# A change to a kernel

A Trainium2 kernel in Tile for eight cores. Each change is traced through the code before it is run; then its result is given, and at the end why.

## The inputs

From the reference program:

~~~python
kernel_name = 'mk_adj_ffn_d1_adj_r2_81d2a6'
~~~

The reference program's inputs, by name, type and shape, before any split over the cores:

~~~text
x: bfloat16 [2048, 512]
adj: bfloat16 [2048, 2048]
L0_gnn_W_q: bfloat16 [512, 512]
L0_gnn_b_q: bfloat16 [512]
L0_gnn_W_k: bfloat16 [512, 512]
L0_gnn_b_k: bfloat16 [512]
L0_gnn_W_v: bfloat16 [512, 512]
L0_gnn_b_v: bfloat16 [512]
L0_ffn_Wr: bfloat16 [512, 8]
L0_ffn_Wg_s: bfloat16 [512, 1024]
L0_ffn_Wu_s: bfloat16 [512, 1024]
L0_ffn_Wd_s: bfloat16 [1024, 512]
L0_ffn_Wg: bfloat16 [8, 512, 1024]
L0_ffn_Wu: bfloat16 [8, 512, 1024]
L0_ffn_Wd: bfloat16 [8, 1024, 512]
~~~

## The kernel

This version passes the check below.

~~~python
import concourse.bass as bass
from concourse import mybir
from concourse.masks import make_identity
BF = mybir.dt.bfloat16
F32 = mybir.dt.float32
U32 = mybir.dt.uint32
I32 = mybir.dt.int32
ET = mybir.EngineType
ALU = mybir.AluOpType
AF = mybir.ActivationFunctionType
AX = mybir.AxisListType
GROUPS = [list(range(8))]
C = 128
PAY = 4 * C + 16
NEG = 10000.0
def input_shard_spec():
    return {
        "x": (("core_a", "core_b", "hbm"), None),
        "adj": (("core_a", "core_b", "hbm"), None),
    }
def gather(tc, out, src):
    with tc.collective(replica_groups=GROUPS, shared_outs=[out], sems=1) as cc:
        (recv,) = cc.sems
        inc = cc.remote_dma_broadcast_einops(out, src, remote_sem=recv, repeat="R p f -> S p R f")
        cc.wait_inc(recv, inc, acquire=[out])
def gather_each(tc, pairs):
    with tc.collective(replica_groups=GROUPS, shared_outs=[o for o, _ in pairs], sems=len(pairs)) as cc:
        incs = [cc.remote_dma_broadcast_einops(o, i, remote_sem=r, repeat="R p f -> S p R f") for (o, i), r in zip(pairs, cc.sems)]
        for (o, _), r, n in zip(pairs, cc.sems, incs):
            cc.wait_inc(r, n, acquire=[o])
def alltoall(tc, out, src):
    with tc.collective(replica_groups=GROUPS, shared_outs=[out], sems=1) as cc:
        (recv,) = cc.sems
        inc = cc.remote_dma_broadcast_einops(out, src, remote_sem=recv, rearrange="R p S f -> S p R f")
        cc.wait_inc(recv, inc, acquire=[out])
def kernel(tc, ins, outs):
    nc = tc.nc
    x, adj = ins["x"], ins["adj"]
    out = outs[0]
    pid = nc.sync.partition_id()
    with tc.sbuf_pool(name="sb", bufs=1) as sb, tc.sbuf_pool(name="wk", bufs=2) as wk, \
            tc.psum_pool(name="ps", bufs=8) as psp:
        def ps(shape, dt=F32):
            return psp.tile(shape, dt, name="ps", tag="mm")
        xs = sb.tile([128, 2, 512], BF, name="xs")
        xv = x[:, :].rearrange("(n p) d -> p n d", p=128)
        nc.sync.dma_start(out=xs[:, 0], in_=xv[:, 0])
        nc.scalar.dma_start(out=xs[:, 1], in_=xv[:, 1])
        wq = sb.tile([128, 4, 512], BF, name="wq", tag="wq")
        wkk = sb.tile([128, 4, 512], BF, name="wkk", tag="wkk")
        for b in range(2):
            nc.sync.dma_start(out=wq[:, 2 * b:2 * b + 2], in_=ins["L0_gnn_W_q"][:, :].rearrange("(n p) d -> p n d", p=128)[:, 2 * b:2 * b + 2])
            nc.scalar.dma_start(out=wkk[:, 2 * b:2 * b + 2], in_=ins["L0_gnn_W_k"][:, :].rearrange("(n p) d -> p n d", p=128)[:, 2 * b:2 * b + 2])
        av = adj[:, :].rearrange("(n p) d -> p n d", p=128)
        adjs = sb.tile([128, 2, 2048], BF, name="adjs", tag="adjs")
        bq = sb.tile([128, 4], BF, name="bq")
        bk = sb.tile([128, 4], BF, name="bk")
        bvb = sb.tile([128, 512], BF, name="bvb")
        wr = sb.tile([128, 4, 8], BF, name="wr")
        wv = sb.tile([128, 4, 512], BF, name="wv")
        nc.scalar.dma_start(out=bq[:], in_=ins["L0_gnn_b_q"][:].rearrange("(n p) -> p n", p=128))
        nc.scalar.dma_start(out=bk[:], in_=ins["L0_gnn_b_k"][:].rearrange("(n p) -> p n", p=128))
        nc.sync.dma_start(out=adjs[:, 0], in_=av[:, 0])
        dummy = sb.tile([128, 512], BF, name="dummy")
        nc.vector.memset(dummy[:], 0.0)
        ident = sb.tile([128, 128], BF, name="ident")
        make_identity(nc, ident[:])
        mhalf = sb.tile([128, 1], F32, name="mhalf")
        nc.gpsimd.memset(mhalf[:], -0.5)
        ebase = sb.tile([128, 8], F32, name="ebase")
        nc.gpsimd.memset(ebase[:], 2.718281828459045)
        ltri = sb.tile([128, 128], BF, name="ltri")
        nc.gpsimd.memset(ltri[:], 1.0)
        nc.gpsimd.affine_select(out=ltri[:], in_=ltri[:], pattern=[[1, 128]], compare_op=ALU.is_gt, fill=0.0, base=0, channel_multiplier=-1)
        iota8 = sb.tile([128, 8], F32, name="iota8")
        nc.gpsimd.iota(iota8[:], pattern=[[1, 8]], base=0, channel_multiplier=0, allow_small_or_imprecise_dtypes=True)
        iota1 = sb.tile([128, C], BF, name="iota1")
        nc.gpsimd.iota(iota1[:], pattern=[[1, C]], base=1, channel_multiplier=0, allow_small_or_imprecise_dtypes=True)
        ones = sb.tile([128, 128], BF, name="ones")
        nc.vector.memset(ones[:], 1.0)
        sge = [sb.tile([128, 4, C], BF, name="sge%d" % k) for k in range(3)]
        upe = [sb.tile([128, 4, C], BF, name="upe%d" % k) for k in range(3)]
        def layernorm_stats(src, nm):
            st = sb.tile([128, 6], F32, name="st" + nm)
            mv = sb.tile([128, 2], F32, name="mv" + nm)
            rs = sb.tile([128, 1], F32, name="rs" + nm)
            nc.vector.bn_stats(out=st[:], in_=src)
            nc.vector.bn_aggr(out=mv[:], in_=st[:])
            nc.gpsimd.tensor_scalar(out=rs[:], in0=mv[:, 1:2], scalar1=1e-5, scalar2=None, op0=ALU.add)
            nc.gpsimd.tensor_tensor(out=rs[:], in0=rs[:], in1=mhalf[:], op=ALU.pow)
            return mv, rs
        def layernorm_apply(src, dst, mv, rs):
            nc.vector.tensor_scalar(out=dst, in0=src, scalar1=mv[:, 0:1], scalar2=rs[:], op0=ALU.subtract, op1=ALU.mult)
        def layernorm(src, dst, nm):
            layernorm_apply(src, dst, *layernorm_stats(src, nm))
        def transpose_tile(src, dst, copy):
            pt = ps([128, 4, 128], BF)
            for c in range(4):
                nc.tensor.transpose(pt[:, c], src[:, 128 * c:128 * c + 128], ident[:])
            return copy(out=dst, in_=pt[:])
        def after(inst, dep):
            tc.add_manual_dep(inst.ins, dep.ins.name, mybir.DependencyInfo(mybir.DependencyClass.Sync, mybir.DependencyReason.DATA), reason="order")
        def follow(inst, dep):
            tc.add_manual_dep(inst.ins, dep.ins.name, mybir.DependencyInfo(mybir.DependencyClass.NoSync, mybir.DependencyReason.DATA), reason="order")
        def warm(n):
            for _ in range(n):
                p = ps([128, 512])
                nc.tensor.matmul(p[:], lhsT=dummy[:, 0:128], rhs=dummy[:], start=True, stop=True)
        xn = sb.tile([128, 2, 512], BF, name="xn")
        xnt = sb.tile([128, 2, 4, 128], BF, name="xnt")
        xnt_all = [sb.tile([128, 8, 4, 128], BF, name="xnt_all%d" % j, tag="xa%d" % j) for j in range(2)]
        xn_all = sb.tile([128, 8, 2, 512], BF, name="xn_all", tag="big")
        m = sb.tile([128, 4, 512], BF, name="m", tag="m")
        pm4 = [ps([128, 512]) for _ in range(4)]
        def fold(o):
            for c in range(4):
                mm = nc.tensor.matmul(pm4[c][:], lhsT=wq[:, o, 128 * c:128 * c + 128], rhs=wkk[:, o], start=o == 0, stop=o == 3)
            return mm
        with tc.manual_schedule(engines={ET.PE, ET.DVE, ET.Pool}), tc.collective(replica_groups=GROUPS, shared_outs=[t[:] for t in xnt_all] + [xn_all[:]], sems=3) as cc:
            sems = cc.sems
            warm(9)
            lns = [layernorm_stats(xs[:, j], "a%d" % j) for j in range(2)]
            for j in range(2):
                layernorm_apply(xs[:, j], xn[:, j], *lns[j])
            transpose_tile(xn[:, 0], xnt[:, 0], nc.vector.tensor_copy)
            first = fold(0)
            done = transpose_tile(xn[:, 1], xnt[:, 1], nc.vector.tensor_copy)
            for o in range(1, 4):
                fold(o)
            incs = [cc.remote_dma_broadcast_einops(xnt_all[j][:].rearrange("p r c t -> p r (c t)"), xnt[:, j].rearrange("p c t -> p (c t)"), remote_sem=sems[j], repeat="R p f -> S p R f") for j in range(2)]
            for j in range(2):
                cc.wait_inc(sems[j], incs[j], acquire=[xnt_all[j][:]])
            inc = cc.remote_dma_broadcast_einops(xn_all[:].rearrange("p r c t -> p r (c t)"), xn[:].rearrange("p c t -> p (c t)"), remote_sem=sems[2], repeat="R p f -> S p R f")
            cc.wait_inc(sems[2], inc, acquire=[xn_all[:]])
        for t in sge + upe:
            follow(nc.vector.memset(t[:], 0.0), done)
        for c in range(4):
            (nc.scalar.copy if c % 2 == 0 else nc.vector.tensor_copy)(out=m[:, c], in_=pm4[c][:])
        after(nc.sync.dma_start(out=adjs[:, 1], in_=av[:, 1]), first)
        KS = -1.0 / (512.0 ** 0.5) / NEG
        vps = ps([128, 8])
        for c in range(4):
            for o in range(4):
                nc.tensor.matmul(vps[:, c:c + 1], lhsT=wkk[:, o, 128 * c:128 * c + 128], rhs=bq[:, o:o + 1], start=o == 0, stop=o == 3)
        for c in range(4):
            for o in range(4):
                nc.tensor.matmul(vps[:, 4 + c:5 + c], lhsT=wq[:, o, 128 * c:128 * c + 128], rhs=bk[:, o:o + 1], start=o == 0, stop=o == 3)
        gb = sb.tile([128, 4], F32, name="gb")
        wc = sb.tile([128, 4], BF, name="wc")
        nc.vector.tensor_copy(out=gb[:], in_=vps[:, 0:4])
        nc.vector.tensor_copy(out=wc[:], in_=vps[:, 4:8])
        gt = sb.tile([128, 4, 2, 128], BF, name="gt")
        for c in range(4):
            p = ps([128, 2, 128])
            for k in range(4):
                nc.tensor.matmul(p[:], lhsT=m[:, k, 128 * c:128 * c + 128], rhs=xnt[:, :, k], start=k == 0, stop=k == 3)
            nc.vector.tensor_scalar(out=gt[:, c], in0=p[:], scalar1=gb[:, c:c + 1], scalar2=KS, op0=ALU.add, op1=ALU.mult)
        bqb = sb.tile([128, 4, 128], BF, name="bqb")
        bqc = nc.vector.tensor_copy(out=bqb[:], in_=bq[:].unsqueeze(2).to_broadcast((128, 4, 128)))
        follow(bqc, done)
        cps = ps([128, 2])
        for i in range(2):
            for c in range(4):
                nc.tensor.matmul(cps[:, i:i + 1], lhsT=xnt[:, i, c], rhs=wc[:, c:c + 1], start=c == 0, stop=False)
            for c in range(4):
                nc.tensor.matmul(cps[:, i:i + 1], lhsT=bqb[:, c], rhs=bk[:, c:c + 1], start=False, stop=c == 3)
        cb = sb.tile([128, 2], F32, name="cb")
        nc.vector.tensor_scalar(out=cb[:], in0=cps[:], scalar1=KS, scalar2=None, op0=ALU.mult)
        x1 = sb.tile([128, 2, 512], F32, name="x1")
        h = sb.tile([128, 2, 512], BF, name="h")
        ht = sb.tile([128, 2, 4, 128], BF, name="ht")
        wvt = sb.tile([128, 4, 512], BF, name="wvt")
        S = [{}, {}]
        gate = None
        adjv = adjs[:].rearrange("p i (r j t) -> p i j r t", r=8, j=2)
        def scores(i):
            nonlocal gate
            zt = sb.tile([128, 4, 512], BF, name="zt%d" % i, tag="zp%d" % i)
            u = sb.tile([128, 4, 512], BF, name="u%d" % i, tag="u%d" % i)
            mm4 = sb.tile([128, 4], F32, name="mm4%d" % i)
            mn = sb.tile([128, 1], F32, name="mn%d" % i)
            def least(q):
                nc.vector.tensor_tensor_reduce(out=u[:, q], in0=u[:, q], in1=zt[:, q], scale=1.0, scalar=3e38, op0=ALU.add, op1=ALU.min, accum_out=mm4[:, q:q + 1])
            for q in range(4):
                j, g = q // 2, q % 2
                p = ps([128, 4, 128])
                for c in range(4):
                    mm = nc.tensor.matmul(p[:], lhsT=gt[:, c, i], rhs=xnt_all[j][:, 4 * g:4 * g + 4, c, :], start=c == 0, stop=c == 3)
                nc.scalar.activation(out=zt[:, q], in_=p[:].rearrange("p a b -> p (a b)"), func=AF.Identity, bias=cb[:, i:i + 1])
                tv = u[:, q].rearrange("p (a b) -> p a b", a=4)
                nc.vector.tensor_tensor(out=tv, in0=zt[:, q].rearrange("p (a b) -> p a b", a=4), in1=adjv[:, i, j, 4 * g:4 * g + 4], op=ALU.mult)
                if q > 0:
                    least(q - 1)
                nc.vector.tensor_scalar(out=zt[:, q], in0=u[:, q], scalar1=0.0, scalar2=None, op0=ALU.is_equal)
            least(3)
            nc.vector.tensor_reduce(out=mn[:], in_=mm4[:], axis=AX.X, op=ALU.min)
            nc.vector.tensor_scalar(out=mn[:], in0=mn[:], scalar1=NEG, scalar2=None, op0=ALU.mult)
            gate = mm
            S[i].update(u=u, mn=mn)
        def exps(i):
            u, mn = S[i]["u"], S[i]["mn"]
            pe = sb.tile([128, 16, 128], BF, name="pe%d" % i, tag="zp%d" % i)
            ss2 = sb.tile([128, 2], F32, name="ss2%d" % i)
            rsum = sb.tile([128, 1], F32, name="rsum%d" % i)
            at = sb.tile([128, 16, 128], BF, name="at%d" % i, tag="at%d" % i)
            for b in range(2):
                nc.scalar.activation(out=pe[:, 8 * b:8 * b + 8].rearrange("p a b -> p (a b)"), in_=u[:, 2 * b:2 * b + 2].rearrange("p a b -> p (a b)"), func=AF.Exp, bias=mn[:], scale=-NEG, accum_out=ss2[:, b:b + 1])
            S[i].update(at=at, rsum=rsum, pe=pe, ss2=ss2)
        def flip(i, g, copy):
            pt = ps([128, 4, 128], BF)
            for k in range(4):
                nc.tensor.transpose(pt[:, k], S[i]["pe"][:, 4 * g + k], ident[:])
            copy(out=S[i]["at"][:, 4 * g:4 * g + 4], in_=pt[:])
        def sums(i):
            ss2, rsum = S[i]["ss2"], S[i]["rsum"]
            nc.vector.tensor_tensor(out=rsum[:], in0=ss2[:, 0:1], in1=ss2[:, 1:2], op=ALU.add)
            nc.vector.reciprocal(out=rsum[:], in_=rsum[:])
        def mix(i):
            at = S[i]["at"]
            ptt = sb.tile([128, 4, 128], BF, name="ptt%d" % i)
            p = ps([128, 4, 128])
            for c in range(4):
                for k in range(16):
                    nc.tensor.matmul(p[:, c], lhsT=xn_all[:, k % 8, k // 8, 128 * c:128 * c + 128], rhs=at[:, k], start=k == 0, stop=k == 15)
            (nc.vector.tensor_copy if i == 0 else nc.scalar.copy)(out=ptt[:], in_=p[:])
            S[i].update(ptt=ptt)
        def project(i):
            ptt = S[i]["ptt"]
            p = ps([128, 512])
            for c in range(4):
                nc.tensor.matmul(p[:], lhsT=ptt[:, c], rhs=wvt[:, c], start=c == 0, stop=c == 3)
            S[i].update(o=p)
        def residual(i):
            p = S[i]["o"]
            o1 = sb.tile([128, 512], F32, name="o1%d" % i, tag="o1")
            nc.vector.scalar_tensor_tensor(out=o1[:], in0=p[:], scalar=S[i]["rsum"][:], in1=bvb[:], op0=ALU.mult, op1=ALU.add)
            nc.vector.scalar_tensor_tensor(out=x1[:, i], in0=o1[:], scalar=0.0, in1=xs[:, i], op0=ALU.max, op1=ALU.add)
            layernorm(x1[:, i], h[:, i], "b%d" % i)
        def logits(i):
            n = str(i)
            transpose_tile(h[:, i], ht[:, i], nc.vector.tensor_copy)
            lps = ps([128, 8])
            for c in range(4):
                nc.tensor.matmul(lps[:], lhsT=ht[:, i, c], rhs=wr[:, c], start=c == 0, stop=c == 3)
            lg = sb.tile([128, 8], F32, name="lg" + n)
            nc.vector.tensor_copy(out=lg[:], in_=lps[:])
            top = sb.tile([128, 8], F32, name="top" + n)
            idx = sb.tile([128, 8], U32, name="idx" + n)
            idf = sb.tile([128, 2], F32, name="idf" + n)
            oh1 = sb.tile([128, 8], F32, name="oh1" + n)
            oh2 = sb.tile([128, 8], F32, name="oh2" + n)
            sel = sb.tile([128, 8], BF, name="sel" + n)
            nc.vector.max_with_indices(top[:], idx[:], lg[:])
            nc.vector.tensor_copy(out=idf[:], in_=idx[:, 0:2])
            nc.vector.tensor_scalar(out=oh1[:], in0=iota8[:], scalar1=idf[:, 0:1], scalar2=None, op0=ALU.is_equal)
            nc.vector.tensor_scalar(out=oh2[:], in0=iota8[:], scalar1=idf[:, 1:2], scalar2=None, op0=ALU.is_equal)
            nc.vector.tensor_tensor(out=sel[:], in0=oh1[:], in1=oh2[:], op=ALU.add)
            S[i].update(top=top, oh1=oh1, oh2=oh2, sel=sel)
        def places(i):
            n = str(i)
            sel = S[i]["sel"]
            pps = ps([128, 16])
            nc.tensor.matmul(pps[:, 0:8], lhsT=ltri[:], rhs=sel[:], start=True, stop=True)
            nc.tensor.matmul(pps[:, 8:16], lhsT=ones[:], rhs=sel[:], start=True, stop=True)
            pmi = sb.tile([128, 8], BF, name="pm" + n)
            nc.vector.scalar_tensor_tensor(out=pmi[:], in0=pps[:, 0:8], scalar=1.0, in1=sel[:], op0=ALU.add, op1=ALU.mult)
            d = sb.tile([128, 8, C], BF, name="dsp" + n)
            for g in range(2):
                nc.vector.tensor_tensor(out=d[:, 4 * g:4 * g + 4], in0=iota1[:].unsqueeze(1).to_broadcast((128, 4, C)), in1=pmi[:, 4 * g:4 * g + 4].unsqueeze(2).to_broadcast((128, 4, C)), op=ALU.is_equal)
            xd = sb.tile([128, 8, PAY], BF, name="xd" + n, tag="xd")
            nc.vector.memset(xd[:, :, 4 * C:], 0.0)
            nc.vector.tensor_copy(out=xd[:, :, 4 * C:4 * C + 1], in_=pps[:, 8:16].unsqueeze(2))
            S[i].update(d=d, xd=xd)
        def dispatch(i):
            n = str(i)
            d, xd = S[i]["d"], S[i]["xd"]
            for g in range(2):
                for c in range(4):
                    p = ps([128, 4, C])
                    nc.tensor.matmul(p[:], lhsT=h[:, i, 128 * c:128 * c + 128], rhs=d[:, 4 * g:4 * g + 4], start=True, stop=True)
                    (nc.vector.tensor_copy if i == 1 and c % 2 == 1 else nc.scalar.copy)(out=xd[:, 4 * g:4 * g + 4, C * c:C * c + C], in_=p[:])
            xr = sb.tile([128, 8, PAY], BF, name="xr" + n)
            alltoall(tc, xr[:], xd[:])
            S[i].update(xr=xr)
        def weights(i):
            n = str(i)
            top, oh1, oh2 = S[i]["top"], S[i]["oh1"], S[i]["oh2"]
            sm = sb.tile([128, 1], F32, name="sm" + n)
            es = sb.tile([128, 8], F32, name="es" + n)
            w1 = sb.tile([128, 1], F32, name="w1" + n)
            w2 = sb.tile([128, 1], F32, name="w2" + n)
            w = sb.tile([128, 8], F32, name="wf" + n)
            nc.gpsimd.tensor_scalar(out=es[:], in0=top[:], scalar1=top[:, 0:1], scalar2=None, op0=ALU.subtract)
            nc.gpsimd.tensor_tensor(out=es[:], in0=ebase[:], in1=es[:], op=ALU.pow)
            yield
            nc.vector.tensor_reduce(out=sm[:], in_=es[:], axis=AX.X, op=ALU.add)
            nc.vector.reciprocal(out=sm[:], in_=sm[:])
            nc.vector.scalar_tensor_tensor(out=w1[:], in0=es[:, 1:2], scalar=-1.0, in1=sm[:], op0=ALU.add, op1=ALU.mult)
            nc.gpsimd.tensor_tensor(out=w2[:], in0=ebase[:, 0:1], in1=w1[:], op=ALU.pow)
            yield
            nc.vector.tensor_scalar(out=w1[:], in0=w2[:], scalar1=1.0, scalar2=None, op0=ALU.add)
            nc.vector.reciprocal(out=w1[:], in_=w1[:])
            nc.vector.tensor_tensor(out=w2[:], in0=w2[:], in1=w1[:], op=ALU.mult)
            nc.vector.tensor_scalar(out=w[:], in0=oh1[:], scalar1=w1[:], scalar2=None, op0=ALU.mult)
            nc.vector.scalar_tensor_tensor(out=w[:], in0=oh2[:], scalar=w2[:], in1=w[:], op0=ALU.mult, op1=ALU.add)
            dw = sb.tile([128, 8, C], BF, name="dw" + n, tag="wq")
            nc.vector.tensor_tensor(out=dw[:], in0=S[i]["d"][:], in1=w[:].unsqueeze(2).to_broadcast((128, 8, C)), op=ALU.mult)
            S[i].update(dw=dw)
            yield
        wg = sb.tile([128, 4, 1024], BF, name="wg")
        wu = sb.tile([128, 4, 1024], BF, name="wu")
        wd = sb.tile([128, 8, 512], BF, name="wd")
        wgs = sb.tile([128, 4, 1024], BF, name="wgs", tag="wgs")
        wus = sb.tile([128, 4, 1024], BF, name="wus", tag="wus")
        wds = sb.tile([128, 8, 512], BF, name="wds")
        acts = [sb.tile([128, 8, 128], BF, name="acts%d" % i, tag="acts%d" % i) for i in range(2)]
        def shared_up(i, fs):
            for f in fs:
                p = ps([128, 2, 128])
                for b, w in enumerate((wgs, wus)):
                    for c in range(4):
                        nc.tensor.matmul(p[:, b], lhsT=w[:, c, 128 * f:128 * f + 128], rhs=ht[:, i, c], start=c == 0, stop=c == 3)
                sg = wk.tile([128, 128], BF, name="sgs")
                nc.scalar.activation(out=sg[:], in_=p[:, 0], func=AF.Silu)
                nc.vector.tensor_tensor(out=acts[i][:, f], in0=p[:, 1], in1=sg[:], op=ALU.mult)
        def shared_down(i):
            p = ps([128, 512])
            for f in range(8):
                nc.tensor.matmul(p[:], lhsT=acts[i][:, f], rhs=wds[:, f], start=f == 0, stop=f == 7)
            nc.vector.tensor_tensor(out=x1[:, i], in0=x1[:, i], in1=p[:], op=ALU.add)
        def combine_weights(i):
            dw = S[i]["dw"]
            dwt = sb.tile([C, 8, 128], BF, name="dwt%d" % i, tag=("wkk", "m")[i])
            pt = ps([C, 8, 128], BF)
            for e in range(8):
                nc.tensor.transpose(pt[:, e], dw[:, e], ident[:])
            nc.scalar.copy(out=dwt[:], in_=pt[:])
            S[i].update(dwt=dwt)
        def counts(i):
            x = S[i]["xr"]
            nm = sb.tile([1, 2], F32, name="nm%d" % i)
            nmi = sb.tile([1, 2], I32, name="nmi%d" % i)
            nc.vector.tensor_reduce(out=nm[:], in_=x[0:1, :, 4 * C].rearrange("p (g s) -> p g s", g=2), axis=AX.X, op=ALU.max)
            nc.vector.tensor_scalar(out=nmi[:], in0=nm[:], scalar1=1.0, scalar2=float(C), op0=ALU.max, op1=ALU.min)
            S[i].update(nmi=nmi)
        def shapes(i):
            nmi = S[i]["nmi"]
            ns = [nc.values_load(nmi[0:1, g:g + 1], engines=(ET.PE, ET.Activation), min_val=1, max_val=C, skip_runtime_bounds_check_because="clamped to 1..C by the instruction that writes it") for g in range(2)]
            rx = [nc.tensor.shape_register(4 * i + g) for g in range(2)]
            rp = [nc.tensor.shape_register(4 * i + 2 + g) for g in range(2)]
            ra = [nc.scalar.shape_register(2 * i + g) for g in range(2)]
            mv = nc.tensor.move_shape(rx + rp, [pads(pe_k, n, PAY) for n in ns] + [pads(pe_k, n, C) for n in ns])
            mvp = [mv, mv]
            mv = nc.scalar.move_shape(ra, [pads(act_k, n, C) for n in ns])
            mva = [mv, mv]
            act = sb.tile([128, 8, 8, C], BF, name="act%d" % i, tag="big")
            S[i].update(rx=rx, rp=rp, ra=ra, mvp=mvp, mva=mva, act=act)
        pe_k = {v: nc.tensor.to_reg(v) for v in (1, 4, C, PAY)}
        act_k = {v: nc.scalar.to_reg(v) for v in (1, 4, C)}
        def pads(k, n, step):
            return [(k[1], n), (k[step], k[4]), (k[1], k[1]), (k[1], k[1])]
        kk = [0]
        def expert_up(i, gs):
            x, rx, rp, ra, mvp, mva, act = (S[i][k] for k in ("xr", "rx", "rp", "ra", "mvp", "mva", "act"))
            for g in gs:
                for f in range(8):
                    k = kk[0]
                    kk[0] += 1
                    pg, pu = ps([128, 4, C]), ps([128, 4, C])
                    for p, w in ((pg, wg), (pu, wu)):
                        for c in range(4):
                            mm = nc.tensor.matmul(p[:].shape_from_register(rp[g]), lhsT=w[:, c, 128 * f:128 * f + 128], rhs=x[:, 4 * g:4 * g + 4, C * c:C * c + C].shape_from_register(rx[g]), start=c == 0, stop=c == 3)
                            follow(mm, mvp[g])
                    sg = sge[k % 3]
                    aa = nc.scalar.activation(out=sg[:].shape_from_register(ra[g]), in_=pg[:].shape_from_register(ra[g]), func=AF.Silu)
                    follow(aa, mva[g])
                    up = upe[k % 3]
                    aa = nc.scalar.activation(out=up[:].shape_from_register(ra[g]), in_=pu[:].shape_from_register(ra[g]), func=AF.Copy)
                    follow(aa, mva[g])
                    nc.vector.tensor_tensor(out=act[:, f, 4 * g:4 * g + 4], in0=up[:], in1=sg[:], op=ALU.mult)
        def expert_down(i, cs, eo):
            rp, ra, mvp, mva, act = (S[i][k] for k in ("rp", "ra", "mvp", "mva", "act"))
            nw = len(cs)
            for g in range(2):
                for c in cs:
                    p = ps([128, 4, C])
                    for f in range(8):
                        mm = nc.tensor.matmul(p[:].shape_from_register(rp[g]), lhsT=wd[:, f, 128 * c:128 * c + 128], rhs=act[:, f, 4 * g:4 * g + 4].shape_from_register(rp[g]), start=f == 0, stop=f == 7)
                        follow(mm, mvp[g])
                    aa = nc.scalar.activation(out=eot[:, c, 4 * g:4 * g + 4].shape_from_register(ra[g]), in_=p[:].shape_from_register(ra[g]), func=AF.Copy)
                    follow(aa, mva[g])
            per = 4 // nw
            for b in range(8 // per):
                pt = ps([128, per, nw, 128], BF)
                for k2 in range(per):
                    for c in cs:
                        nc.tensor.transpose(pt[:, k2, c - cs[0]], eot[:, c, per * b + k2], ident[:])
                (nc.vector.tensor_copy if b % 2 == 0 else nc.scalar.copy)(out=eo[:, per * b:per * b + per], in_=pt[:].rearrange("p a c t -> p a (c t)"))
        def combine(i, er, lo, n):
            p = ps([128, n])
            for e in range(8):
                nc.tensor.matmul(p[:], lhsT=S[i]["dwt"][:, e], rhs=er[:, e], start=e == 0, stop=e == 7)
            yo = sb.tile([128, n], BF, name="yo%d%d" % (i, lo))
            nc.vector.tensor_tensor(out=yo[:], in0=p[:], in1=x1[:, i, lo:lo + n], op=ALU.add)
            return yo
        def store(i, ya, lo, n):
            nc.sync.dma_start(out=out[:, :].rearrange("(r n p) d -> p n r d", p=128, n=2)[:, i, :, lo:lo + n], in_=ya[:])
        def load(wt, v):
            n = wt.shape[1] // 2
            for b in range(2):
                after(nc.sync.dma_start(out=wt[:, n * b:n * b + n], in_=v[:, n * b:n * b + n]), gate)
        with tc.manual_schedule(engines={ET.PE, ET.DVE, ET.Activation, ET.Pool}):
            scores(0)
            scores(1)
            for t, v in ((wv, ins["L0_gnn_W_v"][:, :].rearrange("(n p) d -> p n d", p=128)), (bvb, ins["L0_gnn_b_v"][:].unsqueeze(0).to_broadcast((128, 512))), (wr, ins["L0_ffn_Wr"][:, :].rearrange("(n p) e -> p n e", p=128))):
                after(nc.sync.dma_start(out=t[:], in_=v), gate)
            for wt, nm in ((wgs, "L0_ffn_Wg_s"), (wus, "L0_ffn_Wu_s"), (wds, "L0_ffn_Wd_s")):
                load(wt, ins[nm][:, :].rearrange("(n p) f -> p n f", p=128))
            for wt, nm in ((wg, "L0_ffn_Wg"), (wu, "L0_ffn_Wu"), (wd, "L0_ffn_Wd")):
                load(wt, ins[nm][bass.ds(pid, 1), :, :].rearrange("e (n p) f -> p (e n) f", p=128))
            eot = sb.tile([128, 4, 8, C], BF, name="eot", tag="adjs")
            nc.gpsimd.memset(eot[:], 0.0)
            exps(0)
            warm(4)
            flip(0, 0, nc.scalar.copy)
            flip(0, 1, nc.scalar.copy)
            flip(0, 2, nc.scalar.copy)
            flip(0, 3, nc.scalar.copy)
            exps(1)
            mix(0)
            for o in range(4):
                transpose_tile(wv[:, o], wvt[:, :, 128 * o:128 * o + 128], nc.vector.tensor_copy)
            flip(1, 0, nc.scalar.copy)
            flip(1, 1, nc.scalar.copy)
            flip(1, 2, nc.scalar.copy)
            flip(1, 3, nc.scalar.copy)
            sums(0)
            project(0)
            residual(0)
            mix(1)
            sums(1)
            logits(0)
            project(1)
            shared_up(0, range(0, 2))
            places(0)
            residual(1)
            shared_up(0, range(2, 4))
            dispatch(0)
            wa = weights(0)
            next(wa)
            shared_up(0, range(4, 8))
            shared_down(0)
            logits(1)
            shared_up(1, range(0, 3))
            places(1)
            shared_up(1, range(3, 6))
            dispatch(1)
            wb = weights(1)
            next(wb)
            counts(0)
            next(wa)
            shared_up(1, range(6, 8))
            shared_down(1)
            shapes(0)
            expert_up(0, (0,))
            next(wa)
            counts(1)
            next(wb)
            expert_up(0, (1,))
            shapes(1)
            e0 = sb.tile([128, 8, 512], BF, name="eo0", tag="eo")
            expert_down(0, [0, 1, 2, 3], e0)
            combine_weights(0)
            r0 = sb.tile([128, 8, 512], BF, name="er0", tag="xa0")
            alltoall(tc, r0[:], e0[:])
            next(wb)
            expert_up(1, (0,))
            combine_weights(1)
            ya = sb.tile([128, 8, 512], BF, name="ya", tag="wgs")
            yo0 = combine(0, r0, 0, 512)
            gather(tc, ya[:], yo0[:])
            store(0, ya, 0, 512)
            expert_up(1, (1,))
            parts = [(0, 1), (2,), (3,)]
            eos = [sb.tile([128, 8, 128 * len(q)], BF, name="eos%d" % k, tag=("zp0", "zp1", "acts0")[k]) for k, q in enumerate(parts)]
            ers = [sb.tile([128, 8, 128 * len(q)], BF, name="ers%d" % k, tag=("u0", "u1", "acts1")[k]) for k, q in enumerate(parts)]
            yas = [sb.tile([128, 8, 256], BF, name="yas%d" % k, tag=("at0", "at1")[k]) for k in range(2)]
            spots = [yas[0][:], yas[1][:, :, 0:128], yas[1][:, :, 128:256]]
            with tc.collective(replica_groups=GROUPS, shared_outs=[t[:] for t in ers + yas], sems=6) as cc:
                sems = cc.sems
                def back(k):
                    return cc.remote_dma_broadcast_einops(ers[k][:], eos[k][:], remote_sem=sems[k], rearrange="R p S f -> S p R f")
                def share(k):
                    yo = combine(1, ers[k], 128 * parts[k][0], 128 * len(parts[k]))
                    return cc.remote_dma_broadcast_einops(spots[k], yo[:], remote_sem=sems[3 + k], repeat="R p f -> S p R f")
                expert_down(1, parts[0], eos[0])
                b0 = back(0)
                expert_down(1, parts[1], eos[1])
                cc.wait_inc(sems[0], b0, acquire=[ers[0][:]])
                b1 = back(1)
                expert_down(1, parts[2], eos[2])
                b2 = back(2)
                s0 = share(0)
                cc.wait_inc(sems[1], b1, acquire=[ers[1][:]])
                s1 = share(1)
                cc.wait_inc(sems[2], b2, acquire=[ers[2][:]])
                s2 = share(2)
                cc.wait_inc(sems[3], s0, acquire=[spots[0]])
                store(1, yas[0], 0, 256)
                cc.wait_inc(sems[4], s1, acquire=[spots[1]])
                cc.wait_inc(sems[5], s2, acquire=[spots[2]])
                store(1, yas[1], 256, 256)
~~~

## The check

Each version is built for the chip and then run in the instruction-level simulator with its race detector on. The run must end, and the outputs must be finite and agree with the reference within bounds. A version can fail by a data race, a semaphore race, a deadlock, NaN or inf, wrong values, a read of memory that it has not written, or a refusal by the build. The simulator fills memory that was never written with NaN and refuses most reads of bytes that still belong to an earlier tile. Tile gives a tile its slot at its first write; tiles of one tag take their slots in the order in which the code first writes them, while other ready work may be reordered; a deadlock over slots is found when the kernel is built.

## Change 1, to the kernel above

~~~diff
--- before.py
+++ after.py
@@ -116,7 +116,76 @@
             for c in range(4):
                 mm = nc.tensor.matmul(pm4[c][:], lhsT=wq[:, o, 128 * c:128 * c + 128], rhs=wkk[:, o], start=o == 0, stop=o == 3)
             return mm
-        with tc.manual_schedule(engines={ET.PE, ET.DVE, ET.Pool}), tc.collective(replica_groups=GROUPS, shared_outs=[t[:] for t in xnt_all] + [xn_all[:]], sems=3) as cc:
+        KS = -1.0 / (512.0 ** 0.5) / NEG
+        x1 = sb.tile([128, 2, 512], F32, name="x1")
+        h = sb.tile([128, 2, 512], BF, name="h")
+        ht = sb.tile([128, 2, 4, 128], BF, name="ht")
+        wvt = sb.tile([128, 4, 512], BF, name="wvt")
+        S = [{}, {}]
+        gate = None
+        adjv = adjs[:].rearrange("p i (r j t) -> p i j r t", r=8, j=2)
+        gt = sb.tile([128, 4, 2, 128], BF, name="gt")
+        gb = sb.tile([128, 4], F32, name="gb")
+        wc = sb.tile([128, 4], BF, name="wc")
+        bqb = sb.tile([128, 4, 128], BF, name="bqb")
+        cb = sb.tile([128, 2], F32, name="cb")
+        def biases():
+            vps = ps([128, 8])
+            for k, (w, b) in enumerate(((wkk, bq), (wq, bk))):
+                for c in range(4):
+                    for o in range(4):
+                        nc.tensor.matmul(vps[:, 4 * k + c:4 * k + c + 1], lhsT=w[:, o, 128 * c:128 * c + 128], rhs=b[:, o:o + 1], start=o == 0, stop=o == 3)
+            nc.vector.tensor_scalar(out=gb[:], in0=vps[:, 0:4], scalar1=KS, scalar2=None, op0=ALU.mult)
+            nc.vector.tensor_copy(out=wc[:], in_=vps[:, 4:8])
+            nc.vector.tensor_copy(out=bqb[:], in_=bq[:].unsqueeze(2).to_broadcast((128, 4, 128)))
+        def queries(i):
+            p = ps([128, 4, 128])
+            for c in range(4):
+                for k in range(4):
+                    nc.tensor.matmul(p[:, c], lhsT=m[:, k, 128 * c:128 * c + 128], rhs=xnt[:, i, k], start=k == 0, stop=k == 3)
+                if i == 0:
+                    nc.vector.tensor_scalar(out=gt[:, c, i], in0=p[:, c], scalar1=KS, scalar2=gb[:, c:c + 1], op0=ALU.mult, op1=ALU.add)
+                else:
+                    nc.scalar.activation(out=gt[:, c, i], in_=p[:, c], func=AF.Identity, scale=KS, bias=gb[:, c:c + 1])
+        def offsets():
+            cps = ps([128, 2])
+            for i in range(2):
+                for c in range(4):
+                    nc.tensor.matmul(cps[:, i:i + 1], lhsT=xnt[:, i, c], rhs=wc[:, c:c + 1], start=c == 0, stop=False)
+                for c in range(4):
+                    nc.tensor.matmul(cps[:, i:i + 1], lhsT=bqb[:, c], rhs=bk[:, c:c + 1], start=False, stop=c == 3)
+            nc.vector.tensor_scalar(out=cb[:], in0=cps[:], scalar1=KS, scalar2=None, op0=ALU.mult)
+        def least(i, q):
+            u, zt, mm4 = S[i]["u"], S[i]["zt"], S[i]["mm4"]
+            nc.vector.tensor_tensor_reduce(out=u[:, q], in0=u[:, q], in1=zt[:, q], scale=1.0, scalar=3e38, op0=ALU.add, op1=ALU.min, accum_out=mm4[:, q:q + 1])
+        def score(i, q, mul):
+            nonlocal gate
+            if q == 0:
+                S[i].update(zt=sb.tile([128, 4, 512], BF, name="zt%d" % i, tag="zp%d" % i), u=sb.tile([128, 4, 512], BF, name="u%d" % i, tag="u%d" % i),
+                            mm4=sb.tile([128, 4], F32, name="mm4%d" % i), mn=sb.tile([128, 1], F32, name="mn%d" % i))
+            u, zt = S[i]["u"], S[i]["zt"]
+            j, g = q // 2, q % 2
+            p = ps([128, 4, 128])
+            for c in range(4):
+                gate = nc.tensor.matmul(p[:], lhsT=gt[:, c, i], rhs=xnt_all[j][:, 4 * g:4 * g + 4, c, :], start=c == 0, stop=c == 3)
+            nc.scalar.activation(out=zt[:, q], in_=p[:].rearrange("p a b -> p (a b)"), func=AF.Identity, bias=cb[:, i:i + 1])
+            tv = u[:, q].rearrange("p (a b) -> p a b", a=4)
+            mul(out=tv, in0=zt[:, q].rearrange("p (a b) -> p a b", a=4), in1=adjv[:, i, j, 4 * g:4 * g + 4], op=ALU.mult)
+            if q > 0:
+                least(i, q - 1)
+            nc.vector.tensor_scalar(out=zt[:, q], in0=u[:, q], scalar1=0.0, scalar2=None, op0=ALU.is_equal)
+        def peak(i):
+            least(i, 3)
+            mm4, mn = S[i]["mm4"], S[i]["mn"]
+            nc.vector.tensor_reduce(out=mn[:], in_=mm4[:], axis=AX.X, op=ALU.min)
+            nc.vector.tensor_scalar(out=mn[:], in0=mn[:], scalar1=NEG, scalar2=None, op0=ALU.mult)
+        def exps(i, b):
+            if b == 0:
+                S[i].update(pe=sb.tile([128, 16, 128], BF, name="pe%d" % i, tag="zp%d" % i), ss2=sb.tile([128, 2], F32, name="ss2%d" % i),
+                            rsum=sb.tile([128, 1], F32, name="rsum%d" % i), at=sb.tile([128, 16, 128], BF, name="at%d" % i, tag="at%d" % i))
+            u, mn, pe, ss2 = (S[i][k] for k in ("u", "mn", "pe", "ss2"))
+            nc.scalar.activation(out=pe[:, 8 * b:8 * b + 8].rearrange("p a b -> p (a b)"), in_=u[:, 2 * b:2 * b + 2].rearrange("p a b -> p (a b)"), func=AF.Exp, bias=mn[:], scale=-NEG, accum_out=ss2[:, b:b + 1])
+        with tc.manual_schedule(engines={ET.PE, ET.DVE, ET.Pool, ET.Activation}), tc.collective(replica_groups=GROUPS, shared_outs=[t[:] for t in xnt_all] + [xn_all[:]], sems=3) as cc:
             sems = cc.sems
             warm(9)
             lns = [layernorm_stats(xs[:, j], "a%d" % j) for j in range(2)]
@@ -124,88 +193,37 @@
                 layernorm_apply(xs[:, j], xn[:, j], *lns[j])
             transpose_tile(xn[:, 0], xnt[:, 0], nc.vector.tensor_copy)
             first = fold(0)
-            done = transpose_tile(xn[:, 1], xnt[:, 1], nc.vector.tensor_copy)
+            transpose_tile(xn[:, 1], xnt[:, 1], nc.vector.tensor_copy)
             for o in range(1, 4):
-                fold(o)
+                last = fold(o)
             incs = [cc.remote_dma_broadcast_einops(xnt_all[j][:].rearrange("p r c t -> p r (c t)"), xnt[:, j].rearrange("p c t -> p (c t)"), remote_sem=sems[j], repeat="R p f -> S p R f") for j in range(2)]
+            after(nc.sync.dma_start(out=adjs[:, 1], in_=av[:, 1]), first)
+            after(nc.sync.dma_start(out=wv[:], in_=ins["L0_gnn_W_v"][:, :].rearrange("(n p) d -> p n d", p=128)), last)
+            for t in sge + upe:
+                nc.vector.memset(t[:], 0.0)
             for j in range(2):
                 cc.wait_inc(sems[j], incs[j], acquire=[xnt_all[j][:]])
             inc = cc.remote_dma_broadcast_einops(xn_all[:].rearrange("p r c t -> p r (c t)"), xn[:].rearrange("p c t -> p (c t)"), remote_sem=sems[2], repeat="R p f -> S p R f")
+            for c in range(4):
+                (nc.scalar.copy if c % 2 == 0 else nc.vector.tensor_copy)(out=m[:, c], in_=pm4[c][:])
+            biases()
+            queries(0)
+            offsets()
+            V, P = nc.vector.tensor_tensor, nc.gpsimd.tensor_tensor
+            score(0, 0, V)
+            score(0, 1, V)
+            queries(1)
+            score(0, 2, V)
+            score(0, 3, V)
+            peak(0)
+            score(1, 0, P)
+            score(1, 1, P)
+            exps(0, 0)
+            score(1, 2, P)
+            exps(0, 1)
+            score(1, 3, V)
+            peak(1)
             cc.wait_inc(sems[2], inc, acquire=[xn_all[:]])
-        for t in sge + upe:
-            follow(nc.vector.memset(t[:], 0.0), done)
-        for c in range(4):
-            (nc.scalar.copy if c % 2 == 0 else nc.vector.tensor_copy)(out=m[:, c], in_=pm4[c][:])
-        after(nc.sync.dma_start(out=adjs[:, 1], in_=av[:, 1]), first)
-        KS = -1.0 / (512.0 ** 0.5) / NEG
-        vps = ps([128, 8])
-        for c in range(4):
-            for o in range(4):
-                nc.tensor.matmul(vps[:, c:c + 1], lhsT=wkk[:, o, 128 * c:128 * c + 128], rhs=bq[:, o:o + 1], start=o == 0, stop=o == 3)
-        for c in range(4):
-            for o in range(4):
-                nc.tensor.matmul(vps[:, 4 + c:5 + c], lhsT=wq[:, o, 128 * c:128 * c + 128], rhs=bk[:, o:o + 1], start=o == 0, stop=o == 3)
-        gb = sb.tile([128, 4], F32, name="gb")
-        wc = sb.tile([128, 4], BF, name="wc")
-        nc.vector.tensor_copy(out=gb[:], in_=vps[:, 0:4])
-        nc.vector.tensor_copy(out=wc[:], in_=vps[:, 4:8])
-        gt = sb.tile([128, 4, 2, 128], BF, name="gt")
-        for c in range(4):
-            p = ps([128, 2, 128])
-            for k in range(4):
-                nc.tensor.matmul(p[:], lhsT=m[:, k, 128 * c:128 * c + 128], rhs=xnt[:, :, k], start=k == 0, stop=k == 3)
-            nc.vector.tensor_scalar(out=gt[:, c], in0=p[:], scalar1=gb[:, c:c + 1], scalar2=KS, op0=ALU.add, op1=ALU.mult)
-        bqb = sb.tile([128, 4, 128], BF, name="bqb")
-        bqc = nc.vector.tensor_copy(out=bqb[:], in_=bq[:].unsqueeze(2).to_broadcast((128, 4, 128)))
-        follow(bqc, done)
-        cps = ps([128, 2])
-        for i in range(2):
-            for c in range(4):
-                nc.tensor.matmul(cps[:, i:i + 1], lhsT=xnt[:, i, c], rhs=wc[:, c:c + 1], start=c == 0, stop=False)
-            for c in range(4):
-                nc.tensor.matmul(cps[:, i:i + 1], lhsT=bqb[:, c], rhs=bk[:, c:c + 1], start=False, stop=c == 3)
-        cb = sb.tile([128, 2], F32, name="cb")
-        nc.vector.tensor_scalar(out=cb[:], in0=cps[:], scalar1=KS, scalar2=None, op0=ALU.mult)
-        x1 = sb.tile([128, 2, 512], F32, name="x1")
-        h = sb.tile([128, 2, 512], BF, name="h")
-        ht = sb.tile([128, 2, 4, 128], BF, name="ht")
-        wvt = sb.tile([128, 4, 512], BF, name="wvt")
-        S = [{}, {}]
-        gate = None
-        adjv = adjs[:].rearrange("p i (r j t) -> p i j r t", r=8, j=2)
-        def scores(i):
-            nonlocal gate
-            zt = sb.tile([128, 4, 512], BF, name="zt%d" % i, tag="zp%d" % i)
-            u = sb.tile([128, 4, 512], BF, name="u%d" % i, tag="u%d" % i)
-            mm4 = sb.tile([128, 4], F32, name="mm4%d" % i)
-            mn = sb.tile([128, 1], F32, name="mn%d" % i)
-            def least(q):
-                nc.vector.tensor_tensor_reduce(out=u[:, q], in0=u[:, q], in1=zt[:, q], scale=1.0, scalar=3e38, op0=ALU.add, op1=ALU.min, accum_out=mm4[:, q:q + 1])
-            for q in range(4):
-                j, g = q // 2, q % 2
-                p = ps([128, 4, 128])
-                for c in range(4):
-                    mm = nc.tensor.matmul(p[:], lhsT=gt[:, c, i], rhs=xnt_all[j][:, 4 * g:4 * g + 4, c, :], start=c == 0, stop=c == 3)
-                nc.scalar.activation(out=zt[:, q], in_=p[:].rearrange("p a b -> p (a b)"), func=AF.Identity, bias=cb[:, i:i + 1])
-                tv = u[:, q].rearrange("p (a b) -> p a b", a=4)
-                nc.vector.tensor_tensor(out=tv, in0=zt[:, q].rearrange("p (a b) -> p a b", a=4), in1=adjv[:, i, j, 4 * g:4 * g + 4], op=ALU.mult)
-                if q > 0:
-                    least(q - 1)
-                nc.vector.tensor_scalar(out=zt[:, q], in0=u[:, q], scalar1=0.0, scalar2=None, op0=ALU.is_equal)
-            least(3)
-            nc.vector.tensor_reduce(out=mn[:], in_=mm4[:], axis=AX.X, op=ALU.min)
-            nc.vector.tensor_scalar(out=mn[:], in0=mn[:], scalar1=NEG, scalar2=None, op0=ALU.mult)
-            gate = mm
-            S[i].update(u=u, mn=mn)
-        def exps(i):
-            u, mn = S[i]["u"], S[i]["mn"]
-            pe = sb.tile([128, 16, 128], BF, name="pe%d" % i, tag="zp%d" % i)
-            ss2 = sb.tile([128, 2], F32, name="ss2%d" % i)
-            rsum = sb.tile([128, 1], F32, name="rsum%d" % i)
-            at = sb.tile([128, 16, 128], BF, name="at%d" % i, tag="at%d" % i)
-            for b in range(2):
-                nc.scalar.activation(out=pe[:, 8 * b:8 * b + 8].rearrange("p a b -> p (a b)"), in_=u[:, 2 * b:2 * b + 2].rearrange("p a b -> p (a b)"), func=AF.Exp, bias=mn[:], scale=-NEG, accum_out=ss2[:, b:b + 1])
-            S[i].update(at=at, rsum=rsum, pe=pe, ss2=ss2)
         def flip(i, g, copy):
             pt = ps([128, 4, 128], BF)
             for k in range(4):
@@ -236,9 +254,10 @@
             nc.vector.scalar_tensor_tensor(out=o1[:], in0=p[:], scalar=S[i]["rsum"][:], in1=bvb[:], op0=ALU.mult, op1=ALU.add)
             nc.vector.scalar_tensor_tensor(out=x1[:, i], in0=o1[:], scalar=0.0, in1=xs[:, i], op0=ALU.max, op1=ALU.add)
             layernorm(x1[:, i], h[:, i], "b%d" % i)
+        def turn(i):
+            transpose_tile(h[:, i], ht[:, i], nc.vector.tensor_copy)
         def logits(i):
             n = str(i)
-            transpose_tile(h[:, i], ht[:, i], nc.vector.tensor_copy)
             lps = ps([128, 8])
             for c in range(4):
                 nc.tensor.matmul(lps[:], lhsT=ht[:, i, c], rhs=wr[:, c], start=c == 0, stop=c == 3)
@@ -378,7 +397,7 @@
                     aa = nc.scalar.activation(out=up[:].shape_from_register(ra[g]), in_=pu[:].shape_from_register(ra[g]), func=AF.Copy)
                     follow(aa, mva[g])
                     nc.vector.tensor_tensor(out=act[:, f, 4 * g:4 * g + 4], in0=up[:], in1=sg[:], op=ALU.mult)
-        def expert_down(i, cs, eo):
+        def expert_down(i, cs, eo, between=None):
             rp, ra, mvp, mva, act = (S[i][k] for k in ("rp", "ra", "mvp", "mva", "act"))
             nw = len(cs)
             for g in range(2):
@@ -389,6 +408,7 @@
                         follow(mm, mvp[g])
                     aa = nc.scalar.activation(out=eot[:, c, 4 * g:4 * g + 4].shape_from_register(ra[g]), in_=p[:].shape_from_register(ra[g]), func=AF.Copy)
                     follow(aa, mva[g])
+            res = between() if between else None
             per = 4 // nw
             for b in range(8 // per):
                 pt = ps([128, per, nw, 128], BF)
@@ -396,6 +416,7 @@
                     for c in cs:
                         nc.tensor.transpose(pt[:, k2, c - cs[0]], eot[:, c, per * b + k2], ident[:])
                 (nc.vector.tensor_copy if b % 2 == 0 else nc.scalar.copy)(out=eo[:, per * b:per * b + per], in_=pt[:].rearrange("p a c t -> p a (c t)"))
+            return res
         def combine(i, er, lo, n):
             p = ps([128, n])
             for e in range(8):
@@ -410,35 +431,34 @@
             for b in range(2):
                 after(nc.sync.dma_start(out=wt[:, n * b:n * b + n], in_=v[:, n * b:n * b + n]), gate)
         with tc.manual_schedule(engines={ET.PE, ET.DVE, ET.Activation, ET.Pool}):
-            scores(0)
-            scores(1)
-            for t, v in ((wv, ins["L0_gnn_W_v"][:, :].rearrange("(n p) d -> p n d", p=128)), (bvb, ins["L0_gnn_b_v"][:].unsqueeze(0).to_broadcast((128, 512))), (wr, ins["L0_ffn_Wr"][:, :].rearrange("(n p) e -> p n e", p=128))):
+            for t, v in ((bvb, ins["L0_gnn_b_v"][:].unsqueeze(0).to_broadcast((128, 512))), (wr, ins["L0_ffn_Wr"][:, :].rearrange("(n p) e -> p n e", p=128))):
                 after(nc.sync.dma_start(out=t[:], in_=v), gate)
             for wt, nm in ((wgs, "L0_ffn_Wg_s"), (wus, "L0_ffn_Wu_s"), (wds, "L0_ffn_Wd_s")):
                 load(wt, ins[nm][:, :].rearrange("(n p) f -> p n f", p=128))
             for wt, nm in ((wg, "L0_ffn_Wg"), (wu, "L0_ffn_Wu"), (wd, "L0_ffn_Wd")):
                 load(wt, ins[nm][bass.ds(pid, 1), :, :].rearrange("e (n p) f -> p (e n) f", p=128))
+            warm(2)
+            flip(0, 0, nc.scalar.copy)
+            flip(0, 1, nc.scalar.copy)
+            for o in range(4):
+                transpose_tile(wv[:, o], wvt[:, :, 128 * o:128 * o + 128], nc.vector.tensor_copy)
+            flip(0, 2, nc.scalar.copy)
+            flip(0, 3, nc.scalar.copy)
+            exps(1, 0)
+            exps(1, 1)
+            mix(0)
+            flip(1, 0, nc.scalar.copy)
+            flip(1, 1, nc.vector.tensor_copy)
+            flip(1, 2, nc.scalar.copy)
+            flip(1, 3, nc.vector.tensor_copy)
             eot = sb.tile([128, 4, 8, C], BF, name="eot", tag="adjs")
             nc.gpsimd.memset(eot[:], 0.0)
-            exps(0)
-            warm(4)
-            flip(0, 0, nc.scalar.copy)
-            flip(0, 1, nc.scalar.copy)
-            flip(0, 2, nc.scalar.copy)
-            flip(0, 3, nc.scalar.copy)
-            exps(1)
-            mix(0)
-            for o in range(4):
-                transpose_tile(wv[:, o], wvt[:, :, 128 * o:128 * o + 128], nc.vector.tensor_copy)
-            flip(1, 0, nc.scalar.copy)
-            flip(1, 1, nc.scalar.copy)
-            flip(1, 2, nc.scalar.copy)
-            flip(1, 3, nc.scalar.copy)
             sums(0)
             project(0)
             residual(0)
             mix(1)
             sums(1)
+            turn(0)
             logits(0)
             project(1)
             shared_up(0, range(0, 2))
@@ -448,9 +468,11 @@
             dispatch(0)
             wa = weights(0)
             next(wa)
-            shared_up(0, range(4, 8))
+            shared_up(0, range(4, 7))
+            turn(1)
+            shared_up(0, range(7, 8))
+            logits(1)
             shared_down(0)
-            logits(1)
             shared_up(1, range(0, 3))
             places(1)
             shared_up(1, range(3, 6))
@@ -491,16 +513,19 @@
                 def back(k):
                     return cc.remote_dma_broadcast_einops(ers[k][:], eos[k][:], remote_sem=sems[k], rearrange="R p S f -> S p R f")
                 def share(k):
-                    yo = combine(1, ers[k], 128 * parts[k][0], 128 * len(parts[k]))
+                    return send(k, mixed(k))
+                def mixed(k):
+                    return combine(1, ers[k], 128 * parts[k][0], 128 * len(parts[k]))
+                def send(k, yo):
                     return cc.remote_dma_broadcast_einops(spots[k], yo[:], remote_sem=sems[3 + k], repeat="R p f -> S p R f")
                 expert_down(1, parts[0], eos[0])
                 b0 = back(0)
                 expert_down(1, parts[1], eos[1])
                 cc.wait_inc(sems[0], b0, acquire=[ers[0][:]])
                 b1 = back(1)
-                expert_down(1, parts[2], eos[2])
+                y0 = expert_down(1, parts[2], eos[2], lambda: mixed(0))
                 b2 = back(2)
-                s0 = share(0)
+                s0 = send(0, y0)
                 cc.wait_inc(sems[1], b1, acquire=[ers[1][:]])
                 s1 = share(1)
                 cc.wait_inc(sems[2], b2, acquire=[ers[2][:]])
~~~

### Trace

1. The hunks, in order.
 (a) `KS`, `x1`, `h`, `ht`, `wvt`, `S`, `gate`, `adjv`, `gt`, `gb`, `wc`, `bqb`, `cb` move up. New helpers are `biases`, `queries`, `offsets`, `least`, `score`, `peak` and `exps(i, b)`.
 (b) The first manual block gains `ET.Activation` and now holds the m copies, scores, peaks and `exps(0, *)`. `done` goes and `last` comes. `wv` and `adjs[:, 1]` are loaded there, and the memsets of `sge`/`upe` move in. The wait on `sems[2]` moves to the end.
 (c) The old score section is removed.
 (d) `turn(i)` is split off `logits`.
 (e) `expert_down` gains `between` and a return value.
 (f) The second block is reordered: `warm(2)`, flips, wv transposes, `exps(1, *)`, the `eot` memset, `turn` and `logits(1)`.
 (g) `share` is split into `mixed` and `send`.

2. Names. Does anything still refer to `done`, `scores` or one-argument `exps`? The two `follow(..., done)` lines are deleted, and every call is now `score(...)` or `exps(i, b)`. `nonlocal gate` binds to `gate = None` in the kernel body. `load` and the two remaining `after(..., gate)` lines run after all the scores, so `gate` is then the matmul of `score(1, 3, V)` with c = 3. `last` is the return of `fold(3)`, which returns `mm`. `S[i]` receives zt, u, mm4 and mn at q == 0, and pe, ss2, rsum and at at b == 0, all before use.

3. `biases`. For k = 0 the columns are 0..3 with `wkk`, `bq`; for k = 1 they are 4..7 with `wq`, `bk`, as before. Each column is a group of four matmuls completed before the next group's start. The Trainium skill (PSUM page) says `first_mm` clears bits over the bank and not data, so finished columns survive. The result is `gb = KS * vps` in F32, while `wc` stays raw.

4. `queries(0)`. The tile `[128, 4, 128]` F32 is 2048 bytes, one bank. Column c = 0 takes four matmuls, then DVE reads `p[:, 0]`, then PE starts c = 1 in the same bank. Is that a bank conflict? Both accesses are to one tile, and Tile serializes a same-bank pair of two engines within a tensor, so PE's group 1 waits for DVE's read. It is the same for c = 2 and 3, and for ACT in `queries(1)`. The clearing by group c + 1 touches no open group.

5. Algebra. Previously `(p + gb) * KS`; now `p * KS + gb` with gb already scaled by KS. On ACT, `func=AF.Identity, scale=KS, bias=gb` computes func(scale * in + bias), the same value. The input k slices `xnt[:, i, k]` give for each i what `xnt[:, :, k]` gave for both. The output `gt[:, c, i]` is 128 wide, and both i are written: i = 0 before `score(0, 0)`, i = 1 before `score(1, 0)`. Only fp32 rounding differs.

6. `offsets`. It reads `wc` and `bqb`, both written in `biases`, and `cb` is written before the first `score`. The accumulation of eight matmuls per column is unchanged.

7. Pool operands. `P` is `nc.gpsimd.tensor_tensor` with out `u`, in0 `zt`, in1 `adjs`. All three are SBUF BF16; the PSUM tile `p` is read only by ACT. GpSimd therefore touches no PSUM. Does a Pool instruction read partitions another core wrote just before? `zt` comes from ACT and `adjs` from DMA, with tracked semaphores; no Pool result feeds the next Pool instruction. DVE's `is_equal` and `least` read `u` across engines, which Tile orders.

8. Score order for i = 0. For q = 0 there is a mult and then `zt = (u == 0)`. For q = 1 there is a mult, `least(0, 0)`, then is_equal. For q = 3: `least(0, 2)`, is_equal, and then `peak` does `least(0, 3)`. All four columns of `mm4` are written before the reduce. `queries(1)` between q = 1 and q = 2 uses another PSUM tile. For i = 1, `exps(0, 0)` falls after q = 1 and `exps(0, 1)` after q = 2; both use only index-0 buffers.

9. Slot `zp0`. zt0 and pe0 share one slot. pe0's first write is `exps(0, 0)`. zt0's last accessor is `least(0, 3)` in `peak(0)`, traced before. Could ACT block on DVE while DVE blocks on ACT? DVE's path to `peak(0)` needs ACT's zt writes for `score(0, 0..3)`, all earlier in ACT's order. No cycle. For `zp1`, `exps(1, 0)` comes after `peak(1)`.

10. PSUM slots. Eight banks share tag `mm`. pm4 holds four from `fold(0)`; the transposes use one at a time. The m copies are traced before `vps`, and ACT and DVE perform them without needing any later PE tile. After that each tile has a direct evacuation: vps, queries, cps, then scores. ACT order is m copies, `score(0, 0)`, `score(0, 1)`, `queries(1)`, `score(0, 2)`; PE produces them in the same order. No circular wait appears.

11. The first collective. Readers of `xnt_all[0]` and `[1]` come after `cc.wait_inc(sems[j], ...)` with acquire. Compute on an acquired tile inside an open collective is also what the last collective does in its combines. Could a peer stall? Each core issues all three broadcasts before any score, with Pool order: layernorm, two broadcasts, waits, third broadcast, then the P multiplies. So no core's send waits on compute that needs a later receive. `xn_all` is first read in `mix(0)`, after the wait on `sems[2]`. The sources `xn` and `xnt` are not rewritten. Which queue carries the wait is not printed; neither engine order depends on it here.

12. Loads. `adjs[:, 1]` is traced before `score(1, *)` reads it, and `wv` before its transposes. Both have data tracking besides the manual edge. `eot`, tag `adjs`, is first written after the last adjs readers `score(1, 2, P)` and `score(1, 3, V)`. `dw` takes `wq` and `dwt0` takes `wkk` long after `biases`.

13. Space. All moved tiles keep shape and tag; no new SBUF tag appears, so the total does not grow.

14. Second block. `flip(0, *)` needs pe0 (both halves traced) and `at0`. `mix(0)` follows the four flips. `project(0)` needs `wvt`, whose four column blocks are filled before. `turn(0)` follows `residual(0)` and precedes `logits(0)` and `shared_up(0)`. `turn(1)` follows `residual(1)`, then `logits(1)`, then `shared_up(1)` and `places(1)`. Moving `logits(1)` ahead of `shared_down(0)` touches disjoint buffers: ht/lg against acts0/x1[:, 0].

15. `between`. For parts[2], the matmuls and copies to `eot[:, 3]` are issued, then `mixed(0)` runs `combine(1, ers[0], 0, 256)`. `wait_inc(sems[0], b0, acquire=[ers[0][:]])` is traced earlier, and `dwt1` exists. Could PE wait for ers0 while a peer waits for this core? ers0 needs only each peer's `back(0)`, whose producers `expert_down(1, parts[0])` precede this wait on every core, and `back(1)` is traced before too. `send(0, y0)` comes after `b2`, with the same semaphore `sems[3]` and wait value `s0`. The other calls of `expert_down` pass no `between` and ignore the `None` returned.

16. Weighing. No fault was found. The riskiest new access is pe0's write over zt0 in the middle of the scores; `peak(0)`, traced before `exps(0, 0)`, closes it. Next is PE reading `xnt_all` inside the open collective, closed by the acquire on `sems[j]`. What remains is the unprinted collective mechanism with more work inside it. The forecast is a pass.

Verdict before the run: it passes the check (chance of passing: 85 in 100).

### Result

The version passed the check.

## Why change 1 passed

A near version was refused by the build:

~~~text
ValueError: I-614 (InstTensorCopy): ins[0], tensor 'ps_609', is in PSUM, which the Pool engine (nc.gpsimd) cannot read or write, and the compiler refuses it. Issue this instruction on nc.vector or nc.scalar, or give it a tensor in SBUF
~~~

From that version to this one:

~~~diff
--- before.py
+++ after.py
@@ -449,5 +449,5 @@
             mix(0)
             flip(1, 0, nc.scalar.copy)
-            flip(1, 1, nc.gpsimd.tensor_copy)
+            flip(1, 1, nc.vector.tensor_copy)
             flip(1, 2, nc.scalar.copy)
             flip(1, 3, nc.vector.tensor_copy)
~~~

The change spreads evacuations over more engines, and the easiest break is an engine that cannot reach the operand's memory. `flip` makes `pt = ps([128, 4, 128], BF)`, a PSUM tile, and its last line `copy(out=S[i]["at"][:, 4 * g:4 * g + 4], in_=pt[:])` hands that tile to whatever engine is passed in. The line that keeps it legal is `flip(1, 1, nc.vector.tensor_copy)`.

The near version differs only there, with `nc.gpsimd.tensor_copy`. The build refused it at `I-614 (InstTensorCopy)`, because `ins[0]`, tensor `ps_609`, is in PSUM, which Pool cannot read or write. The Trainium skill's PSUM page states the same rule. With that line on `nc.vector`, the callers pass only `nc.scalar.copy` or `nc.vector.tensor_copy`.

The new Pool work that remains is `P`, passed as `mul` in three scores of index 1. It reads `zt` and `adjv` and writes `u`, all from `sb`; only the ACT line `nc.scalar.activation(out=zt[:, q], ...)` reads the PSUM tile.

Scores may run before the collective block closes: by default `cc.wait_inc` only declares a count and holds no engine, and the matmuls that read `xnt_all[j]` wait through `acquire=[xnt_all[j][:]]`.

On a chip. No chip run of this version is shown, and a pass in the simulator leaves that open.

The trace in hindsight. The forecast was right. Step 7 decided the engine legality of the new Pool multiplies, but it did not take the moved `flip` copies, whose PSUM source is where the near version failed; no step checked those callers' engines, though the printed lines are legal. Step 11 is false in "Pool order: layernorm, two broadcasts, waits, third broadcast": a default `wait_inc` executes nothing, so no waits stand in Pool's order. For the same reason the `wait_inc` whose queue the step calls "not printed" stands in no queue itself; the matmuls that read the acquired tiles wait for its count. Its conclusion holds without the waits: the three sends read only `xn` and `xnt`, which no receive feeds. Step 15's question of PE waiting on `ers[0]` stands: the matmuls in `mixed(0)` do wait, through the acquire, and `back(0)` comes earlier. The pass settles the doubt in step 16 about more work inside the collective, for the simulator only.

To carry over. When PSUM evacuations are redistributed over engines through a `copy` argument, check at every call site that the engine passed in can read PSUM; `nc.gpsimd` cannot.
